# Attention stage: the rescaling of the running sums and the division by the softmax denominator move from the Vector engine to GpSimd

A Trainium2 kernel in raw Bass, reviewed for correctness before it was run.

## The reference

~~~python
import numpy as np
import jax
import jax.numpy as jnp
def _softmax(x, axis=-1):
    return jax.nn.softmax(x, axis=axis)
def _gelu(x):
    return jax.nn.gelu(x, approximate=True)
def _silu(x):
    return jax.nn.silu(x)
def _sigmoid(x):
    return jax.nn.sigmoid(x)
def _layernorm(x, axis=-1, eps=1e-05):
    m = jnp.mean(x, axis=axis, keepdims=True)
    v = jnp.var(x, axis=axis, keepdims=True)
    return (x - m) / jnp.sqrt(v + eps)
def _scatter_add(tgt, idx, src, axis=0):
    return tgt.at[idx].add(src)
def _segment_sum(src, seg, n):
    return jax.ops.segment_sum(src, seg, n)
kernel_name = 'mk_gnn_resnorm_d4_gnn_r8_872fdf'
def setup_inputs(seed: int=0):
    np.random.seed(seed)
    _w = jnp.asarray
    def _rec_inputs():
        import jax
        import jax.numpy as jnp
        _gk = jax.random.key(seed)
        x = -7.329e-05 + 0.9999 * jax.random.normal(jax.random.fold_in(_gk, 1), (1250, 1024), jnp.float32)
        _s = jax.random.randint(jax.random.fold_in(_gk, 2), (10000,), 0, 1250, jnp.int32)
        _d = jax.random.randint(jax.random.fold_in(_gk, 3), (10000,), 0, 1250, jnp.int32)
        _loop = jnp.arange(1250, dtype=jnp.int32)
        src = jnp.concatenate([_s, _d, _loop])
        dst = jnp.concatenate([_d, _s, _loop])
        _o = jnp.argsort(dst, stable=True)
        src = src[_o]
        dst = dst[_o]
        edge_weight = -0.000130211 + 0.031236 * jax.random.normal(jax.random.fold_in(_gk, 13), (21250,), jnp.float32)
        return (x, src, dst, edge_weight)
    x, src, dst, edge_weight = _rec_inputs()
    def _L0_gnn_setup():
        import jax, jax.numpy as jnp
        import numpy as np
        INDIM = 1024
        OUTDIM = 1024
        NNZ = 8192
        N = 6250
        key = jax.random.key(seed)
        k1, k2, k3, k4, k5 = jax.random.split(key, 5)
        x = jax.random.normal(k1, (N, INDIM), dtype=jnp.float32)
        stdv = np.sqrt(6.0 / (INDIM + OUTDIM))
        nnz_weight = jax.random.uniform(k2, (NNZ,), dtype=jnp.float32, minval=-stdv, maxval=stdv)
        bias = jax.random.normal(k3, (OUTDIM,), dtype=jnp.float32) * 0.02
        row = jax.random.randint(k4, (NNZ,), 0, OUTDIM, dtype=jnp.int64)
        col = jax.random.randint(k5, (NNZ,), 0, INDIM, dtype=jnp.int64)
        edge_index = jnp.stack([row, col])
        return {'x': x, 'nnz_weight': nnz_weight, 'bias': bias, 'edge_index': edge_index}
    _L0_gnn_all = _L0_gnn_setup()
    _L0_gnn_in = {k: v for k, v in _L0_gnn_all.items() if k in ('bias',)}
    del _L0_gnn_all
    def _L1_gnn_setup():
        import jax, jax.numpy as jnp
        import numpy as np
        N = 2500
        E = 40000
        IN = 1024
        HID = 256
        H = 4
        D = HID // H
        OUT = 1024
        EPS = 1e-06
        NEG_SLOPE = 0.2
        key = jax.random.key(seed)
        ks = jax.random.split(key, 8)
        x = jax.random.normal(ks[0], (N, IN), dtype=jnp.float32)
        edge_index = jax.random.randint(ks[1], (2, E), 0, N, dtype=jnp.int64)
        s = 0.02
        return {'x': x, 'edge_index': edge_index, 'rms_w': jnp.ones((IN,), dtype=jnp.float32), 'W_down': jax.random.normal(ks[2], (IN, HID), dtype=jnp.float32) * s, 'Wl': jax.random.normal(ks[3], (HID, HID), dtype=jnp.float32) * s, 'Wr': jax.random.normal(ks[4], (HID, HID), dtype=jnp.float32) * s, 'att': jax.random.normal(ks[5], (H, D), dtype=jnp.float32) * s, 'W_up': jax.random.normal(ks[6], (HID, OUT), dtype=jnp.float32) * s}
    _L1_gnn_all = _L1_gnn_setup()
    _L1_gnn_in = {k: v for k, v in _L1_gnn_all.items() if k in ('rms_w', 'W_down', 'Wl', 'Wr', 'att', 'W_up')}
    del _L1_gnn_all
    def _L2_gnn_setup():
        import jax, jax.numpy as jnp
        import numpy as np
        N_NODES = 1250
        N_EDGES = 20000
        DIM = 1024
        key = jax.random.key(seed)
        k1, k2, k3 = jax.random.split(key, 3)
        x = jax.random.normal(k1, (N_NODES, DIM), dtype=jnp.float32)
        edge_index = jax.random.randint(k2, (2, N_EDGES), 0, N_NODES, dtype=jnp.int64)
        W = jax.random.normal(k3, (DIM, DIM), dtype=jnp.float32) * (1.0 / np.sqrt(DIM))
        b = jnp.zeros((DIM,), dtype=jnp.float32)
        return {'x': x, 'edge_index': edge_index, 'W': W, 'b': b}
    _L2_gnn_all = _L2_gnn_setup()
    _L2_gnn_in = {k: v for k, v in _L2_gnn_all.items() if k in ('W', 'b')}
    del _L2_gnn_all
    def _L3_gnn_setup():
        import jax, jax.numpy as jnp
        import numpy as np
        N_NODES = 3125
        N_EDGES = 50000
        D = 1024
        def _sage_layer(h, edge_src, edge_dst, deg_inv, W_self, W_neigh, b):
            msg = h[edge_src]
            agg = jax.ops.segment_sum(msg, edge_dst, num_segments=h.shape[0])
            mean = agg * deg_inv[:, None]
            return h @ W_self + mean @ W_neigh + b
        key = jax.random.key(seed)
        ks = jax.random.split(key, 8)
        s = 1.0 / np.sqrt(D)
        return {'x': jax.random.normal(ks[0], (N_NODES, D), dtype=jnp.float32), 'edge_src': jax.random.randint(ks[1], (N_EDGES,), 0, N_NODES, dtype=jnp.int32), 'edge_dst': jax.random.randint(ks[2], (N_EDGES,), 0, N_NODES, dtype=jnp.int32), 'W_self0': jax.random.normal(ks[3], (D, D), dtype=jnp.float32) * s, 'W_neigh0': jax.random.normal(ks[4], (D, D), dtype=jnp.float32) * s, 'b0': jnp.zeros((D,), dtype=jnp.float32), 'W_self1': jax.random.normal(ks[5], (D, D), dtype=jnp.float32) * s, 'W_neigh1': jax.random.normal(ks[6], (D, D), dtype=jnp.float32) * s, 'b1': jnp.zeros((D,), dtype=jnp.float32)}
    _L3_gnn_all = _L3_gnn_setup()
    _L3_gnn_in = {k: v for k, v in _L3_gnn_all.items() if k in ('W_self0', 'W_neigh0', 'b0', 'W_self1', 'W_neigh1', 'b1')}
    del _L3_gnn_all
    return {'x': x, 'src': src, 'dst': dst, 'edge_weight': edge_weight, 'L0_gnn_bias': _L0_gnn_in['bias'], 'L1_gnn_rms_w': _L1_gnn_in['rms_w'], 'L1_gnn_W_down': _L1_gnn_in['W_down'], 'L1_gnn_Wl': _L1_gnn_in['Wl'], 'L1_gnn_Wr': _L1_gnn_in['Wr'], 'L1_gnn_att': _L1_gnn_in['att'], 'L1_gnn_W_up': _L1_gnn_in['W_up'], 'L2_gnn_W': _L2_gnn_in['W'], 'L2_gnn_b': _L2_gnn_in['b'], 'L3_gnn_W_self0': _L3_gnn_in['W_self0'], 'L3_gnn_W_neigh0': _L3_gnn_in['W_neigh0'], 'L3_gnn_b0': _L3_gnn_in['b0'], 'L3_gnn_W_self1': _L3_gnn_in['W_self1'], 'L3_gnn_W_neigh1': _L3_gnn_in['W_neigh1'], 'L3_gnn_b1': _L3_gnn_in['b1']}
def reference(x, src, dst, edge_weight, L0_gnn_bias, L1_gnn_rms_w, L1_gnn_W_down, L1_gnn_Wl, L1_gnn_Wr, L1_gnn_att, L1_gnn_W_up, L2_gnn_W, L2_gnn_b, L3_gnn_W_self0, L3_gnn_W_neigh0, L3_gnn_b0, L3_gnn_W_self1, L3_gnn_W_neigh1, L3_gnn_b1):
    import jax
    import jax.numpy as jnp
    def _L0_gnn_ref(x, nnz_weight, bias, edge_index):
        import jax, jax.numpy as jnp
        import numpy as np
        INDIM = 1024
        OUTDIM = 1024
        NNZ = 8192
        N = 6250
        row, col = (edge_index[0], edge_index[1])
        W = jnp.zeros((OUTDIM, INDIM), dtype=nnz_weight.dtype).at[row, col].add(nnz_weight)
        return x @ W.T + bias
    def _L1_gnn_ref(x, edge_index, rms_w, W_down, Wl, Wr, att, W_up):
        import jax, jax.numpy as jnp
        import numpy as np
        N = 2500
        E = 40000
        IN = 1024
        HID = 256
        H = 4
        D = HID // H
        OUT = 1024
        EPS = 1e-06
        NEG_SLOPE = 0.2
        n = x.shape[0]
        ms = jnp.mean(jnp.square(x), axis=-1, keepdims=True)
        x = x * jax.lax.rsqrt(ms + EPS) * rms_w
        x = x @ W_down
        loop = jnp.arange(n, dtype=edge_index.dtype)
        src = jnp.concatenate([edge_index[0], loop])
        dst = jnp.concatenate([edge_index[1], loop])
        xl = (x @ Wl).reshape(n, H, D)
        xr = (x @ Wr).reshape(n, H, D)
        msg = xl[src] + xr[dst]
        act = jnp.where(msg > 0, msg, NEG_SLOPE * msg)
        e = jnp.einsum('ehd,hd->eh', act, att)
        m = jax.ops.segment_max(e, dst, num_segments=n)
        p = jnp.exp(e - m[dst])
        denom = jax.ops.segment_sum(p, dst, num_segments=n)
        alpha = p / (denom[dst] + 1e-16)
        out = jax.ops.segment_sum(alpha[..., None] * xl[src], dst, num_segments=n)
        out = out.reshape(n, HID)
        return out @ W_up
    def _L2_gnn_ref(x, edge_index, W, b):
        import jax, jax.numpy as jnp
        import numpy as np
        N_NODES = 1250
        N_EDGES = 20000
        DIM = 1024
        n = x.shape[0]
        loops = jnp.arange(n, dtype=edge_index.dtype)
        src = jnp.concatenate([edge_index[0], loops])
        dst = jnp.concatenate([edge_index[1], loops])
        deg = jax.ops.segment_sum(jnp.ones_like(dst, dtype=x.dtype), dst, num_segments=n)
        dinv = jnp.where(deg > 0, jax.lax.rsqrt(deg), jnp.zeros_like(deg))
        norm = dinv[src] * dinv[dst]
        h = x @ W
        msg = h[src] * norm[:, None]
        out = jax.ops.segment_sum(msg, dst, num_segments=n) + b
        return jax.nn.relu(out)
    def _L3_gnn_ref(x, edge_src, edge_dst, W_self0, W_neigh0, b0, W_self1, W_neigh1, b1):
        import jax, jax.numpy as jnp
        import numpy as np
        N_NODES = 3125
        N_EDGES = 50000
        D = 1024
        def _sage_layer(h, edge_src, edge_dst, deg_inv, W_self, W_neigh, b):
            msg = h[edge_src]
            agg = jax.ops.segment_sum(msg, edge_dst, num_segments=h.shape[0])
            mean = agg * deg_inv[:, None]
            return h @ W_self + mean @ W_neigh + b
        N = x.shape[0]
        deg = jax.ops.segment_sum(jnp.ones_like(edge_dst, dtype=x.dtype), edge_dst, num_segments=N)
        deg_inv = 1.0 / jnp.maximum(deg, 1.0)
        h = jax.nn.relu(_sage_layer(x, edge_src, edge_dst, deg_inv, W_self0, W_neigh0, b0))
        out = _sage_layer(h, edge_src, edge_dst, deg_inv, W_self1, W_neigh1, b1)
        return out
    edge_index = jnp.stack([src, dst])
    x = _layernorm(x + _L0_gnn_ref(x, edge_weight, L0_gnn_bias, edge_index), axis=-1)
    x = _layernorm(x + _L1_gnn_ref(x, edge_index, L1_gnn_rms_w, L1_gnn_W_down, L1_gnn_Wl, L1_gnn_Wr, L1_gnn_att, L1_gnn_W_up), axis=-1)
    x = _layernorm(x + _L2_gnn_ref(x, edge_index, L2_gnn_W, L2_gnn_b), axis=-1)
    x = _layernorm(x + _L3_gnn_ref(x, src, dst, L3_gnn_W_self0, L3_gnn_W_neigh0, L3_gnn_b0, L3_gnn_W_self1, L3_gnn_W_neigh1, L3_gnn_b1), axis=-1)
    return x
_drawn_inputs = setup_inputs
def setup_inputs(seed=0):
    import zlib
    import numpy as np
    out = dict(_drawn_inputs(seed))
    spreads = {'L1_gnn_rms_w': (1.0, 0.6),
     'L2_gnn_b': (0.0, 0.1),
     'L3_gnn_b0': (0.0, 0.1),
     'L3_gnn_b1': (0.0, 0.1)}
    factors = {'L1_gnn_W_down': 3.25,
     'L1_gnn_Wl': 3.272,
     'L1_gnn_Wr': 8.0,
     'L1_gnn_att': 8.0,
     'L1_gnn_W_up': 3.268}
    for name, (base, spread) in spreads.items():
        noise = np.random.default_rng([zlib.crc32(name.encode()), seed]).standard_normal(out[name].shape)
        drawn = base * np.exp(spread * noise) if base else spread * noise
        out[name] = jnp.asarray(drawn.astype(out[name].dtype))
    for name, factor in factors.items():
        out[name] = (out[name] * factor).astype(out[name].dtype)
    return out
~~~

## The kernel before

This version passed the check below.

Parts that the change does not touch are left out, as marked.

~~~python
from contextlib import ExitStack
import concourse.bass as bass
from concourse import mybir
DT = mybir.dt
F32, F32R, I32 = DT.float32, DT.float32r, DT.int32
ALU = mybir.AluOpType
ACT = mybir.ActivationFunctionType
AX = mybir.AxisListType
P = 128
NODES, EDGES = 1250, 21250
FEAT, HID, HEADS = 1024, 256, 4
HEAD_DIM = HID // HEADS
BLOCKS = -(-NODES // P)
ROWS = BLOCKS * P
KB = FEAT // P
HALF = 512
PART = P // 2
QUAD = HALF // P
PAIR = 2 * P
SUB = 55
SUBS = -(-NODES // SUB)
SUB_TILES = 8
WINDOW = SUB_TILES * P
GROUP = 32
ROW_GROUPS = 6
FINE = 8
ROW_FINES = GROUP // FINE * ROW_GROUPS
ROW_EDGES = GROUP * ROW_GROUPS
ROUNDS = -(-P * ROW_EDGES // WINDOW)
EDGES_HELD = (ROUNDS + 1) * WINDOW + P * ROW_EDGES
CELL = 11
CELL_VIEW = 2 * P
CELL_COLS = CELL * BLOCKS
BATCH = 4
BATCHES = -(-NODES // (CELL * BATCH))
CELLS = BATCH * BATCHES
WEIGHT_BATCHES = -(-FEAT // (CELL * BATCH))
CLEARED_BY_POOL = WEIGHT_BATCHES // 2
CELL_ROUNDS = -(-P * ROW_EDGES // CELL_VIEW)
FIELDS = 3
KH = HID // P
QUADS = SUB_TILES // QUAD
FAR_EDGE = 32768.0
NO_NODE = 4 * ROWS
EPS = 1e-5
RMS_EPS = 1e-6
SLOPE = 0.2
BOUND = 40.0
BIG_ROOT = 2.0 ** 50
class Memory:
    def __init__(self, nc, ctx, stage):
        self.nc, self.ctx, self.stage, self.named, self.gathered = nc, ctx, stage, [], []
    def sb(self, name, shape, dtype=F32, side=None):
        return self.ctx.enter_context(self.nc.sbuf_tensor(f"{self.stage}_{name}", shape, dtype, side=side))
    def ps(self, name, shape):
        return self.ctx.enter_context(self.nc.psum_tensor(f"{self.stage}_{name}", shape, F32))
    def sem(self, name):
        self.named.append(self.ctx.enter_context(self.nc.semaphore(f"{self.stage}_{name}")))
# ... lines 59 to 206 left out
def build_graph(nc, g, edge_fields, wt_d, w_hi, w_lo, xt_first, xt_d):
    COUNT_LAG = 1
# ... lines 209 to 444 left out
class WeightSplit:
    def __init__(self, m, name, dram, width, blocks=KB, scale=None):
        self.dram, self.width, self.blocks, self.scale = dram, width, blocks, scale
        self.slots = blocks
        self.hi = m.sb(f"{name}_hi", [P, blocks, width], F32R)
        self.lo = m.sb(f"{name}_lo", [P, blocks, width], F32R)
        self.raw = m.sb(f"{name}_raw", [P, self.slots, width])
        self.raw_ready = m.sems(f"{name}_raw_ready", self.slots)
        self.raw_free = m.sem(f"{name}_raw_free")
        self.hi_ready = m.sem(f"{name}_hi_ready")
    def load(self, sp):
        for k in range(self.blocks):
            if k >= self.slots:
                sp.wait_ge(self.raw_free, k - self.slots + 1)
            sp.dma_start(self.raw[:, k % self.slots, :], self.dram[k * P:(k + 1) * P, :])\
                .then_inc(self.raw_ready[k % self.slots], 16)
    def high(self, act, nc, blocks=None):
        for k in blocks or range(self.blocks):
            act.wait_ge(self.raw_ready[k % self.slots], 16 * (k // self.slots + 1))
            scale = 1.0 if self.scale is None else self.scale[:, k:k + 1]
            nc.scalar.activation(self.hi[:, k, :], self.raw[:, k % self.slots, :], ACT.Copy, scale=scale)\
                .then_inc(self.hi_ready, 1)
    def low(self, dve, nc):
        for k in range(self.blocks):
            dve.wait_ge(self.hi_ready, k + 1)
            scale = 1.0 if self.scale is None else self.scale[:, k:k + 1]
            nc.vector.scalar_tensor_tensor(out=self.lo[:, k, :], in0=self.raw[:, k % self.slots, :], scalar=scale,
                                           in1=self.hi[:, k, :].bitcast(F32), op0=ALU.mult,
                                           op1=ALU.subtract).then_inc(self.raw_free, 1)
# ... lines 474 to 485 left out
class Norm:
# ... lines 487 to 495 left out
    def program(self, dve, nc, out, x, n):
# ... lines 497 to 500 left out
        dve.wait_ge(self.std_ready, n)
        nc.vector.reciprocal(self.rstd[:, :], self.rstd[:, :])
        dve.drain()
        return nc.vector.tensor_scalar(out, x, self.mean_var[:, 0:1], self.rstd[:, :], ALU.subtract,
                                       ALU.mult)
def front_stage(nc, g, io, w_hi, w_lo, xt_first, x1_d, xl_d, xr_d, loop_d, best, summed, first_src, first_got,
                dst_wide):
    EARLY, CLEAR = BLOCKS - 3, 4
    LAST_ROW, OWN_ROWS = (BLOCKS - 1) * P, 56
    with ExitStack() as ctx:
# ... lines 511 to 536 left out
        sub_i = m.sb("sub_i", [P, SUBS], I32)
        lower = m.sb("lower", [P, 1])
        held_row = m.sb("held_row", [P, 2])
        att = m.sb("att", [P, KH])
# ... lines 541 to 564 left out
        block = m.block()
        def own_messages(engine, first, end, heads):
            for h in heads:
                own_xl = bass.AP(xl_d.tensor, first * SUB * HID + h * HEAD_DIM,
                                 [[HID, OWN_ROWS], [SUB * HID, end - first], [1, HEAD_DIM]])
                engine.dma_start(summed[0:OWN_ROWS, first:end, h, 0:HEAD_DIM], own_xl).then_inc(g["own_loaded"], 16)
        def own_scores(engine, first, end, nodes=PART):
            for t in range(2):
                scores = bass.AP(loop_d.tensor, first * SUB * HEADS + t * KH,
                                 [[HEADS, nodes], [SUB * HEADS, end - first], [1, KH]])
                engine.dma_start(best[t * PART:t * PART + nodes, first:end, :], scores)\
                    .then_inc(g["own_loaded"], 16)
        def last_scores(engine, t):
            for j in range(LAST_ROW // SUB, SUBS):
                first = max(j * SUB, LAST_ROW)
                end = min(j * SUB + PART, first + 16 * ((ROWS - first) // 16))
                engine.dma_start(best[t * PART + first - j * SUB:t * PART + end - j * SUB, j, :],
                                 loop_score[first - LAST_ROW:end - LAST_ROW, (BLOCKS - 1) % 2, t * KH:(t + 1) * KH])\
                    .then_inc(s["last_scored"], 16)
        def messages_stored(engine, tiles):
            for u in range(2):
                engine.wait_ge(xl_stored[u], 16 * ((tiles + 1 - u) // 2))
        def scores_stored(engine, tiles):
            for u in range(2):
                engine.wait_ge(xr_stored[u], 48 * ((tiles + 1 - u) // 2))
        @block.sync
        def _(sp):
# ... lines 592 to 659 left out
            for u in range(2):
                sp.wait_ge(y_stored[u], 16 * (BLOCKS // 2))
        @block.gpsimd
        def _(pool):
            pool.iota(node_i[:, :], pattern=[[SUB, SUBS]], base=0, channel_multiplier=1).then_inc(s["counted_up"], 1)
# ... lines 665 to 808 left out
        def _(dve):
# ... lines 810 to 831 left out
            def scale_down(tile):
                u = tile % 2
                dve.wait_ge(s["squared"], tile + 1)
                nc.vector.reciprocal(rms[:, u, 1:2], rms[:, u, 1:2])
                dve.drain()
                dve.wait_ge(s["down_whole"], tile + 1)
                if tile >= 1:
                    dve.wait_ge(s["down_turned"], tile)
                nc.vector.tensor_scalar(down[:, :], down_ps[:, :], rms[:, u, 1:2], None, ALU.mult)\
                    .then_inc(s["down_ready"], 1)
            def take_turned(tile):
# ... lines 843 to 868 left out
            def begin_ranges():
# ... lines 870 to 876 left out
                dve.drain()
                nc.vector.tensor_scalar(sub_nodes[:, 1, :], sub_nodes[:, 0, :], float(SUB - 1), None, ALU.add)
                nc.vector.tensor_scalar(starts[:, 1, :], starts[:, 0, :], float(FINE), None, ALU.add)
                dve.drain()
                nc.vector.tensor_scalar(starts[:, 0, :], starts[:, 0, :], -1.0, FAR_EDGE, ALU.mult, ALU.add)
                dve.drain()
            def number_nodes():
# ... lines 884 to 886 left out
                nc.vector.tensor_copy(g["node"][:, :], node_i[:, :])
                nc.vector.tensor_scalar(lower[:, :], row[:, :], float(PART), -float(PART), ALU.is_ge, ALU.mult)
                nc.vector.tensor_scalar(g["part_sign"][:, 0:1], row[:, :], float(PART), -1.0, ALU.is_lt, ALU.mult)
                nc.vector.tensor_scalar(g["part_sign"][:, 1:2], row[:, :], float(PART), -1.0, ALU.is_ge, ALU.mult)
                dve.drain()
                nc.vector.tensor_scalar(g["node"][:, :], g["node"][:, :], lower[:, :], 1.0, ALU.add, ALU.add)
                nc.vector.tensor_scalar(held_row[:, 0:1], row[:, :], lower[:, :], None, ALU.add)
                dve.drain()
                nc.vector.tensor_scalar(held_row[:, 1:2], held_row[:, 0:1], float(SUB), None, ALU.is_lt)
                dve.drain()
                nc.vector.tensor_scalar(g["node"][:, :], g["node"][:, :], held_row[:, 1:2], -1.0, ALU.mult, ALU.add)
                dve.drain()
                nc.vector.tensor_scalar(g["far_node"][:, :], g["node"][:, :], -BIG_ROOT, None, ALU.mult)
                dve.wait_ge(s["att_loaded"], 16)
                for h in range(HEADS):
                    k, r = h // 2, h % 2 * PART
                    nc.vector.tensor_copy(g["att_rows"][r:r + PART, k, HEADS + h:HEADS + h + 1], att[r:r + PART, k:k + 1])
            def limit_edges():
# ... lines 905 to 910 left out
                nc.vector.tensor_scalar(edge_limits[:, 0:SUBS], edge_limits[:, 0:SUBS],
                                        float(P * ROW_EDGES - FINE), None, ALU.min)
                dve.drain()
                nc.vector.tensor_tensor(edge_limits[:, SUBS:], edge_limits[:, SUBS:], edge_limits[:, 0:SUBS],
# ... lines 915 to 920 left out
                dve.drain()
                nc.vector.tensor_scalar(rounds[:, :], rounds[:, :], 1.0, None, ALU.max)
                dve.drain()
                nc.vector.tensor_copy(g["rounds"][:, 1:2], rounds[:, :])
# ... lines 925 to 931 left out
            for tile in range(BLOCKS + 2):
# ... lines 933 to 967 left out
                if tile == CLEAR:
                    nc.vector.memset(best[:, :, :], 0.0)
                    nc.vector.memset(summed[:, :, :, :], 1.0).then_inc(s["best_clear"], 1)
def attention_stage(nc, g, src_d, dst_d, xl_d, xr_d, best, summed, x1_d, mixed_d, fetched, first_src, first_got,
                    dst_wide):
    UNITS = QUADS * KH
    LAST = SUBS * UNITS
    RAWS = len(fetched.raw)
    FETCH_VISITS, SPLIT_VISITS = (4, 4, 5, 5, 6, 9, 12, 15, 18, 21), (5, 6, 8, 9, 11, 12, 14, 15, 17, 18)
    GOT = 7
    STORE_LAG, AHEAD_VISIT, AHEAD_NEEDS = 5, 17, -(-len(fetched.mixed) * P // SUB)
    rounds = nc.values_load(g["rounds"][0:1, 1:2], min_val=1, max_val=ROUNDS)
    with nc.Fori(0, rounds) as again, ExitStack() as ctx:
        m = Memory(nc, ctx, "attention")
        def slots(name, shape, dtype=F32, n=2):
            return [m.sb(f"{name}{s}", shape, dtype) for s in range(n)]
        src = [first_src] + slots("src", [P, SUB_TILES], I32)
        dst = slots("dst", [P, SUB_TILES], I32, 4)
        wide = [dst_wide, m.sb("dst_wide1", [P, WINDOW], I32)]
        xr = slots("xr", [P, HID], F32R, 3)
        got = [first_got] + slots("got", [P, QUAD, HID], F32, GOT - 1)
        hot_t = slots("hot_t", [P, WINDOW], F32R, 3)
        scaled = slots("scaled", [P, HALF])
        bent = slots("bent", [P, HALF], F32, 3)
        far = slots("far", [P, WINDOW], F32, 3)
        score_rows = m.sb("score_rows", [P, HALF], F32R)
        unit_max = slots("unit_max", [P, QUADS, KH])
        new_best = slots("new_best", [P, KH], F32R)
        fall = slots("fall", [P, KH])
        shift = slots("shift", [P, P + 2 * HEADS], F32R)
        shifted_rows = m.sb("shifted_rows", [P, HALF])
        clamped = m.sb("clamped", [P, QUAD, QUADS * HEADS])
        keep = slots("keep", [SUB, HEADS])
        hot = slots("hot", [P, SUB_TILES + 1, SUB])
        weighted = slots("weighted", [P, SUB_TILES, HEADS, HEAD_DIM + 1])
        inverse = m.sb("inverse", [SUB, HEADS])
        mixed = slots("mixed", [SUB, HID])
        nothing = m.sb("nothing", [ROWS - SUB * SUBS, HEAD_DIM])
        message_ps = [m.ps(f"message_ps{s}", [P, HALF]) for s in range(2)]
        spread_ps = [m.ps(f"spread_ps{s}", [P, HALF]) for s in range(2)]
        row_ps = [m.ps(f"row_ps{s}", [P, HALF]) for s in range(2)]
        mix_ps = [m.ps(f"mix_ps{s}", [P, HALF]) for s in range(2)]
        cleared, nothing_made, nothing_stored = (m.sem(n) for n in "cleared nothing_made nothing_stored".split())
        src_ready, dst_ready, xr_ready, raw_ready = (
            m.sems(f"{n}_ready", k) for n, k in (("src", 3), ("dst", 4), ("xr", 3), ("raw", RAWS)))
        w_high_ready, w_low_ready, next_src, next_loaded, ahead_loaded = (
            m.sem(n) for n in "w_high_ready w_low_ready next_src next_loaded ahead_loaded".split())
        wide_ready = m.sems("wide_ready")
        got_ready = m.sems("got_ready", GOT)
        next_got = m.sem("next_got")
        m.gathered = got_ready + [next_got]
        hot_t_ready, message_ready, scaled_ready, bent_ready, scored, rows_ready, far_ready, spread_out, maxed = (
            m.sem(n) for n in
            "hot_t_ready message_ready scaled_ready bent_ready scored rows_ready far_ready spread_out maxed".split())
        fall_ready, shift_ready, shifted, shifted_out, turned, clamp_ready, exp_ready, keep_ready, hot_ready = (
            m.sem(n) for n in
            "fall_ready shift_ready shifted shifted_out turned clamp_ready exp_ready keep_ready hot_ready".split())
        weighed, mixed_in, out_ready = (m.sem(n) for n in "weighed mixed_in out_ready".split())
        best_found, lowered, summed_up, guarded, inverted = (
            m.sem(n) for n in "best_found lowered summed_up guarded inverted".split())
        ahead_turned, ahead_high, ahead_low, up_ahead = (
            m.sem(n) for n in "ahead_turned ahead_high ahead_low up_ahead".split())
        ahead_hi, ahead_lo, first_x, norm = xr[2], xr[0], fetched.x[0], Norm(m)
        AHEAD_LOADS = 16 * (len(fetched.x) + len(fetched.mixed))
        mixed_stored = m.sems("mixed_stored")
        block = m.block(gpsimd_works=True)
        def held(j, a):
            return got[(j * QUADS + a) % GOT]
        def gathered(j, a):
            n = j * QUADS + a
            if n == 0:
                return g["first_landed"], 16 * QUAD
            return got_ready[n % GOT], 16 * QUAD * (n // GOT + (1 if n % GOT else 0))
        def half_of(u):
            return u % QUADS, u // QUADS
        def pair_of(u):
            a, k = half_of(u)
            return 2 * (a * KH + k), 2 * (a * KH + k) + 2
        @block.sync
        def _(sp):
            def load(j):
                base = sp.value_load(g["edge_first"][0:1, j:j + 1], min_val=0, max_val=P * ROW_EDGES - FINE)
                edge = sp.snap(base + again * WINDOW, min_val=0, max_val=EDGES_HELD - WINDOW)
                window = bass.ds(edge, WINDOW)
                if j >= 3:
                    sp.wait_ge(*gathered(j - 3, QUADS - 1))
                if j >= 1:
                    sp.dma_start(src[j % 3][:, :], src_d[window].rearrange("(p t) -> p t", p=P))\
                        .then_inc(src_ready[j % 3], 16)
                if j >= 2:
                    sp.wait_ge(far_ready, j - 1)
                if j >= 1:
                    sp.dma_start(wide[j % 2][:, :], dst_d[window].partition_broadcast(P)).then_inc(wide_ready[j % 2], 16)
                if j >= 4:
                    sp.wait_ge(hot_ready, j - 3)
                sp.dma_start(dst[j % 4][:, :], dst_d[window].rearrange("(p t) -> p t", p=P))\
                    .then_inc(dst_ready[j % 4], 16)
                if j >= 3:
                    sp.wait_ge(shifted, j - 2)
                else:
# ... lines 1068 to 1085 left out
            def load_ahead():
                for t, tile in enumerate(fetched.x):
                    sp.dma_start(tile[:, :], rows(x1_d, t)).then_inc(ahead_loaded, 16)
                for b in range(2):
                    sp.wait_ge(mixed_stored[b], 16 * ((AHEAD_NEEDS + 1 - b) // 2))
                for t, tile in enumerate(fetched.mixed):
                    sp.dma_start(tile[:, :], rows(mixed_d, t)).then_inc(ahead_loaded, 16)
            def store(j):
                sp.wait_ge(out_ready, j + 1)
                sp.dma_start(mixed_d[j * SUB:(j + 1) * SUB, :], mixed[j % 2][:, :])\
                    .then_inc(mixed_stored[j % 2], 16)
            load(0)
            load(1)
            load(2)
            sp.wait_ge(nothing_made, 1)
            for h in range(HEADS):
                sp.dma_start(mixed_d[SUB * SUBS:ROWS, h * HEAD_DIM:(h + 1) * HEAD_DIM], nothing[:, :])\
                    .then_inc(nothing_stored, 16)
            for j in range(3, SUBS):
# ... lines 1105 to 1113 left out
            for j in range(SUBS - STORE_LAG, SUBS):
                store(j)
            sp.wait_ge(next_loaded, 16)
            sp.wait_ge(nothing_stored, 16 * HEADS)
            sp.wait_ge(ahead_loaded, 16 * (len(fetched.x) + len(fetched.mixed)))
            for r in range(RAWS):
                sp.wait_ge(raw_ready[r], 16 * (len(fetched.rows) // RAWS))
            for s in range(2):
                sp.wait_ge(mixed_stored[s], 16 * ((SUBS + 1 - s) // 2))
        @block.gpsimd
        def _(pool):
            for j in range(SUBS):
                s = j % 3
                if j >= 1:
                    pool.wait_ge(src_ready[s], 16 * (j // 3 + (1 if s else 0)))
                for a in range(QUADS):
                    n = j * QUADS + a
                    if n >= GOT:
                        pool.wait_ge(weighed, n - GOT + 1)
                    if n >= 1:
                        gather_half(nc, held(j, a), src[s], a, xl_d, got_ready[n % GOT])
            pool.wait_ge(next_src, 16)
            pool.wait_ge(weighed, (SUBS * QUADS - 1) // GOT * GOT + 1)
            gather_half(nc, first_got, first_src, 0, xl_d, next_got)
            pool.wait_ge(next_got, 16 * QUAD)
        @block.tensor
        def _(pe):
            def messages(i):
                j, a, k, b = i // UNITS, i % UNITS // KH, i % KH, i % 2
                s = j % 3
                if i == 0:
                    pe.wait_ge(cleared, 1)
                if i % UNITS == 0 and j < 2:
                    pe.wait_ge(hot_t_ready, j + 1)
                if k == 0:
                    pe.wait_ge(*gathered(j, a))
                if i >= 2:
                    pe.wait_ge(bent_ready, i - 1)
                for t in range(QUAD):
                    nc.tensor.matmul(message_ps[b][:, t * P:(t + 1) * P], held(j, a)[:, t, k * P:(k + 1) * P],
                                     g["ident"][:, :], is_transpose=True, start=(t == 0), stop=False,
                                     skip_group_check=True)
                if i % UNITS == 0:
# ... lines 1157 to 1188 left out
            def mix(j, tiles):
                for t in tiles:
                    if t % QUAD == 0:
                        pe.wait_ge(weighed, QUADS * j + t // QUAD + 1)
                    last = nc.tensor.matmul(mix_ps[j % 2][0:2 * SUB, 0:HEADS * (HEAD_DIM + 1)],
                                            hot[j % 2][:, t:t + 2, :].rearrange("p t n -> p (t n)"),
                                            weighted[j % 2][:, t].rearrange("p h d -> p (h d)"), start=(t == 0),
# ... lines 1196 to 1198 left out
            def turn_ahead():
                pe.wait_ge(ahead_loaded, AHEAD_LOADS)
                pe.wait_ge(bent_ready, LAST)
                for k in range(KH):
                    last = nc.tensor.transpose(message_ps[0][:, k * P:(k + 1) * P],
                                               fetched.mixed[0][:, k * P:(k + 1) * P], g["ident"][:, :])
                last.then_inc(ahead_turned, 1)
            def multiply_ahead(k):
# ... lines 1207 to 1248 left out
        def _(act):
            load_table(nc, g, ACT.Exp)
            def mark_far(j):
                if j >= 1:
                    act.wait_ge(wide_ready[j % 2], 16 * ((j + 1) // 2))
                nc.scalar.activation(far[j % 3][:, :].rearrange("p (t e) -> p t e", e=P),
                                     wide[j % 2][:, :].rearrange("p (e t) -> p t e", e=P), ACT.Square,
                                     bias=g["far_node"][:, j:j + 1], scale=BIG_ROOT).then_inc(far_ready, 1)
            def find_nodes(j):
                act.wait_ge(far_ready, j + 1)
                nc.scalar.activation(hot_t[j % 3][:, :], far[j % 3][:, :], ACT.Relu, bias=g["one"][:, :],
                                     scale=-1.0 / BIG_ROOT ** 2).then_inc(hot_t_ready, 1)
            def scale(i):
                act.wait_ge(message_ready, i + 1)
                nc.scalar.activation(scaled[i % 2][:, :], message_ps[i % 2][:, :], ACT.Copy, scale=SLOPE)\
                    .then_inc(scaled_ready, 1)
            def take_rows(j):
                act.wait_ge(scored, (j + 1) * UNITS)
                nc.scalar.activation(score_rows[:, :], row_ps[j % 2][:, :], ACT.Copy).then_inc(rows_ready, 1)
            def keep_sums(j):
                b = j % 2
                by_part = keep[b][:, :].rearrange("p (k t) -> p t k", t=2)
                for part in range(2):
                    last = nc.scalar.activation(by_part[:, part, :], fall[b][part * PART:part * PART + SUB, :], ACT.Exp)
                last.then_inc(keep_ready, 1)
            def take_shifted(j):
                act.wait_ge(shifted, j + 1)
                nc.scalar.activation(shifted_rows[:, :], row_ps[j % 2][:, :], ACT.Copy).then_inc(shifted_out, 1)
            def exponentials(j):
                act.wait_ge(clamp_ready, j + 1)
                nc.scalar.activation(
                    weighted[j % 2][:, :, :, HEAD_DIM].rearrange("p (a t) h -> p t a h", t=QUAD),
                    clamped[:, :, :].rearrange("p t (a h) -> p t a h", a=QUADS), ACT.Exp).then_inc(exp_ready, 1)
            def high(n):
                k, columns = n // 2, slice(n % 2 * HALF, (n % 2 + 1) * HALF)
                act.wait_ge(raw_ready[k % RAWS], 16 * (k // RAWS + 1))
                nc.scalar.activation(fetched.hi[k][:, columns], fetched.raw[k % RAWS][:, columns], ACT.Copy)\
                    .then_inc(w_high_ready, 1)
            mark_far(0)
            find_nodes(0)
            for i in range(LAST + 2 * UNITS):
                j, q = i // UNITS, i % UNITS
                if q == 0 and 2 <= j <= SUBS + 1:
                    exponentials(j - 2)
# ... lines 1293 to 1311 left out
        def _(dve):
# ... lines 1313 to 1326 left out
            def take_best(j):
# ... lines 1328 to 1333 left out
                nc.vector.tensor_tensor(shift[b][:, HEADS:2 * HEADS].rearrange("p (k t) -> p k t", t=2),
                                        now.unsqueeze(2).to_broadcast([P, KH, 2]),
                                        g["part_sign"][:, :].unsqueeze(1).to_broadcast([P, KH, 2]), ALU.mult)\
                    .then_inc(shift_ready, 1)
                nc.vector.tensor_tensor(fall[b][:, :], best[:, j, :], now, ALU.subtract).then_inc(fall_ready, 1)
# ... lines 1339 to 1341 left out
            def find_edges(j):
                dve.wait_ge(dst_ready[j % 4], 16 * (j // 4 + 1))
                shape = [P, SUB_TILES, SUB]
                nc.vector.tensor_tensor(hot[j % 2][:, 0:SUB_TILES, :], g["iota"][:, j * SUB:(j + 1) * SUB].unsqueeze(1)
                                        .to_broadcast(shape), dst[j % 4][:, :].unsqueeze(2).to_broadcast(shape),
                                        ALU.is_equal).then_inc(hot_ready, 1)
            def clamp(j):
                dve.wait_ge(turned, j + 1)
                nc.vector.tensor_scalar(clamped[:, :, :], row_ps[j % 2][:, :].rearrange("p (t r) -> p t r", r=P)
                                        [:, :, 0:QUADS * HEADS], BOUND, None, ALU.min).then_inc(clamp_ready, 1)
            def weigh(j, half):
                b, tiles = j % 2, slice(half * QUAD, (half + 1) * QUAD)
                if half == 0:
                    dve.wait_ge(exp_ready, j + 1)
                nc.vector.tensor_tensor(weighted[b][:, tiles, :, 0:HEAD_DIM].rearrange("p t h d -> p (t h) d"),
                                        held(j, half)[:, :, :].rearrange("p t (h d) -> p (t h) d", h=HEADS),
                                        weighted[b][:, tiles, :, HEAD_DIM:].rearrange("p t h d -> p (t h) d")
                                        .to_broadcast([P, QUAD * HEADS, HEAD_DIM]), ALU.mult)\
                    .then_inc(weighed, 1)
            def finish(j):
                b = j % 2
                whole = summed[0:SUB, j]
                if j == SUBS - 1:
                    dve.wait_ge(keep_ready, j + 1)
                dve.wait_ge(mixed_in, j + 1)
                nc.vector.tensor_tensor(whole, whole, keep[b][:, :].unsqueeze(2)
                                        .to_broadcast([SUB, HEADS, HEAD_DIM + 1]), ALU.mult).then_inc(lowered, 1)
                dve.wait_ge(lowered, j + 1)
                nc.vector.tensor_tensor(whole, mix_ps[b][0:SUB, 0:HEADS * (HEAD_DIM + 1)]
                                        .rearrange("p (h d) -> p h d", h=HEADS), whole, ALU.add).then_inc(summed_up, 1)
                dve.wait_ge(summed_up, j + 1)
                nc.vector.tensor_scalar(inverse[:, :], whole[:, :, HEAD_DIM], 1e-16, None, ALU.add).then_inc(guarded, 1)
                dve.wait_ge(guarded, j + 1)
                nc.vector.reciprocal(inverse[:, :], inverse[:, :]).then_inc(inverted, 1)
                dve.wait_ge(inverted, j + 1)
                if j >= 2:
                    dve.wait_ge(mixed_stored[b], 16 * (j // 2))
                nc.vector.tensor_tensor(mixed[b][:, :].rearrange("p (h d) -> p h d", h=HEADS), whole[:, :, 0:HEAD_DIM],
                                        inverse[:, :].unsqueeze(2).to_broadcast([SUB, HEADS, HEAD_DIM]), ALU.mult)\
                    .then_inc(out_ready, 1)
            def low(n):
                k, columns = n // 2, slice(n % 2 * HALF, (n % 2 + 1) * HALF)
                dve.wait_ge(w_high_ready, n + 1)
                nc.vector.tensor_tensor(fetched.lo[k][:, columns], fetched.raw[k % RAWS][:, columns],
                                        fetched.hi[k][:, columns].bitcast(F32), ALU.subtract).then_inc(w_low_ready, 1)
            def finish_ahead():
                dve.wait_ge(ahead_loaded, AHEAD_LOADS)
                dve.wait_ge(up_ahead, 1)
                for a in range(2):
                    half = first_x[:, a * HALF:(a + 1) * HALF]
                    nc.vector.tensor_tensor(half, message_ps[a][:, :], half, ALU.add)
                dve.drain()
                for a in range(2):
                    nc.vector.bn_stats(norm.stats[:, a, :], first_x[:, a * HALF:(a + 1) * HALF])
                dve.drain()
                nc.vector.bn_aggr(norm.mean_var[:, :], norm.stats[:, :, :]).then_inc(norm.var_ready, 1)
            def normalise_ahead():
                dve.wait_ge(norm.std_ready, 1)
                nc.vector.reciprocal(norm.rstd[:, :], norm.rstd[:, :])
                dve.drain()
                nc.vector.tensor_scalar(first_x[:, :], first_x[:, :], norm.mean_var[:, 0:1], norm.rstd[:, :],
# ... lines 1403 to 1442 left out
class Fetched:
    def __init__(self, m, io):
# ... lines 1445 to 1449 left out
        self.x = [m.sb(f"x{t}", [P, FEAT], side="right") for t in range(2)]
        self.mixed = [m.sb(f"mixed{t}", [P, HID], side="right") for t in range(4)]
        self.rows = [rows(io["L1_gnn_W_up"], k) for k in range(KH)] + [rows(io["L2_gnn_W"], k) for k in range(KB)]
        self.hi = [t[:, :] for t in self.up_hi + self.w_hi]
        self.lo = [t[:, :] for t in self.up_lo + self.w_lo]
GCN, GCN_SUM, SELF, NEIGH, HIDDEN_SUM, SELF_NEXT, NEIGH_NEXT, LAST_SUM = range(8)
def layers_stage(nc, g, io, mixed_d, x1_d, x2_d, x3_d, self_d, hidden_d, out_d, fetched):
    DENSE, SUMS, TURNED = (GCN, SELF, NEIGH, SELF_NEXT, NEIGH_NEXT), (GCN_SUM, HIDDEN_SUM, LAST_SUM), (SELF, SELF_NEXT)
    PHASES, LAST = 8, BLOCKS - 1
    MIXED_SLOTS, UP_SLOTS, UP_AHEAD, MIXED_AHEAD = len(fetched.mixed), 3, 2, 3
    SPLIT, RAWS = len(fetched.w_hi), len(fetched.raw)
    WEIGHTS = {SELF: io["L3_gnn_W_self0"], NEIGH: io["L3_gnn_W_neigh0"], SELF_NEXT: io["L3_gnn_W_self1"],
               NEIGH_NEXT: io["L3_gnn_W_neigh1"]}
    STORED = {GCN: x2_d, GCN_SUM: x3_d, SELF: self_d, HIDDEN_SUM: hidden_d, SELF_NEXT: self_d, LAST_SUM: out_d}
    NORMED = (GCN, GCN_SUM, LAST_SUM)
    BIASES = {GCN_SUM: io["L2_gnn_b"], SELF: io["L3_gnn_b0"], SELF_NEXT: io["L3_gnn_b1"]}
    EVEN, ODD = range(0, BLOCKS, 2), range(1, BLOCKS, 2)
    SIDE_LOADS = ([(GCN_SUM, 0), (SELF, 0)] + [(HIDDEN_SUM, t) for t in EVEN] + [(SELF_NEXT, 0)]
                  + [(LAST_SUM, t) for t in EVEN])
    REST_LOADS = ([(GCN_SUM, t) for t in range(BLOCKS)] + [(HIDDEN_SUM, t) for t in ODD]
# ... lines 1470 to 1480 left out
    with ExitStack() as ctx:
# ... lines 1482 to 1488 left out
        raw = [t[:, :] for t in fetched.raw]
        x, mixed = fetched.x, fetched.mixed
        y = [m.sb(f"y{s}", [P, FEAT]) for s in range(2)]
        side = m.sb("side", [P, FEAT])
# ... lines 1493 to 1518 left out
        def normed_up(t):
            return (x[0] if t == 0 else y[t % 2])[:, :]
        def stored(engine, phase, t):
            o = output(phase, t)
            engine.wait_ge(y_stored[o % 2], 16 * (o // 2 + 1))
        block = m.block(gpsimd_works=True)
        @block.sync
        def _(sp):
            def load_mixed(t):
                sp.wait_ge(mixed_turned, t - MIXED_SLOTS + 1)
                sp.dma_start(mixed[t % MIXED_SLOTS][:, :], rows(mixed_d, t)).then_inc(mixed_ready[t % MIXED_SLOTS], 16)
            def load_up(t):
                if t >= UP_SLOTS:
# ... lines 1532 to 1584 left out
            for phase in range(1, PHASES):
# ... lines 1586 to 1602 left out
                if phase in TURNED:
# ... lines 1604 to 1606 left out
                    load_self(phase + 2, 1)
        @block.gpsimd
        def _(pool):
            def load_raw(r, rows_in):
# ... lines 1611 to 1646 left out
        def _(pe):
            def turn_mixed(t):
# ... lines 1649 to 1654 left out
                for k in range(KH):
                    last = nc.tensor.transpose(mixed_turn(t)[:, k * P:(k + 1) * P],
                                               mixed[t % MIXED_SLOTS][:, k * P:(k + 1) * P], g["ident"][:, :])
                last.then_inc(mixed_turned, 1)
            def multiply_up(t):
# ... lines 1660 to 1835 left out
        def _(dve):
# ... lines 1837 to 1905 left out
            def finish_sum(phase, t):
# ... lines 1907 to 1914 left out
                dve.wait_ge(multiplied, n + 1)
                nc.vector.scalar_tensor_tensor(out=out, in0=y_ps[n % 2][:, :], scalar=g["inverse"][:, t:t + 1],
                                               in1=own[:, :], op0=ALU.mult, op1=ALU.add).then_inc(y_ps_free, 1)
                dve.drain()
                dve.sem_inc(rest_free if t % 2 else side_free, 1)
                if phase == HIDDEN_SUM:
                    nc.vector.tensor_scalar(out, out, 0.0, None, ALU.max).then_inc(y_ready, 1)
                else:
                    normalise(phase, t, out)
            def finish_last():
# ... lines 1925 to 1927 left out
                for h in range(2):
                    columns = slice(h * HALF, (h + 1) * HALF)
                    dve.wait_ge(half_summed, h + 1)
                    nc.vector.scalar_tensor_tensor(out=out[:, columns], in0=y_ps[n % 2][:, columns],
                                                   scalar=g["inverse"][:, LAST:LAST + 1], in1=rest[:, columns],
                                                   op0=ALU.mult, op1=ALU.add)
                    dve.drain()
# ... lines 1935 to 1937 left out
                dve.wait_ge(norm.std_ready, number)
                nc.vector.reciprocal(norm.rstd[:, :], norm.rstd[:, :])
                dve.drain()
                for h in range(2):
# ... lines 1942 to 1988 left out
def graph_layers(nc, io, out):
    def dram(name, shape):
        return nc.dram_tensor(name, shape, F32, kind="Internal").ap()
# ... lines 1992 to 2055 left out
def kernel(**inputs):
# ... lines 2057 to 2084 left out
    io = {n: nc.dram_tensor(f"in_{n}", a.shape, mybir.dt.from_np(a.dtype), kind="ExternalInput").ap()
          for n, a in arrays.items()}
    out = nc.dram_tensor("out", (ROWS, FEAT), F32, kind="ExternalOutput").ap()
# ... lines 2088 to 2091 left out
~~~

## The change

The change takes two elementwise products per 55-node window off the busy Vector queue. These are the scaling of `summed` by `keep`, and the product of the message sums with the reciprocal denominators that fills `mixed`. GpSimd runs them between its gathers, the scaling four windows behind and the division five, and the Vector engine keeps both for the last window so that the tail stays short. `inverse` becomes double-buffered, and new waits on `lowered` and `out_ready` guard the reuse of `keep` and `inverse`.

~~~diff
--- before.py
+++ after.py
@@ -999,9 +999,9 @@
         clamped = m.sb("clamped", [P, QUAD, QUADS * HEADS])
         keep = slots("keep", [SUB, HEADS])
         hot = slots("hot", [P, SUB_TILES + 1, SUB])
         weighted = slots("weighted", [P, SUB_TILES, HEADS, HEAD_DIM + 1])
-        inverse = m.sb("inverse", [SUB, HEADS])
+        inverse = slots("inverse", [SUB, HEADS])
         mixed = slots("mixed", [SUB, HID])
         nothing = m.sb("nothing", [ROWS - SUB * SUBS, HEAD_DIM])
         message_ps = [m.ps(f"message_ps{s}", [P, HALF]) for s in range(2)]
         spread_ps = [m.ps(f"spread_ps{s}", [P, HALF]) for s in range(2)]
@@ -1042,8 +1042,21 @@
             return u % QUADS, u // QUADS
         def pair_of(u):
             a, k = half_of(u)
             return 2 * (a * KH + k), 2 * (a * KH + k) + 2
+        def lower(engine, queue, j):
+            whole = summed[0:SUB, j]
+            queue.wait_ge(keep_ready, j + 1)
+            engine.tensor_tensor(whole, whole, keep[j % 2][:, :].unsqueeze(2)
+                                 .to_broadcast([SUB, HEADS, HEAD_DIM + 1]), ALU.mult).then_inc(lowered, 1)
+        def divide(engine, queue, j):
+            b = j % 2
+            queue.wait_ge(inverted, j + 1)
+            if j >= 2:
+                queue.wait_ge(mixed_stored[b], 16 * (j // 2))
+            engine.tensor_tensor(mixed[b][:, :].rearrange("p (h d) -> p h d", h=HEADS), summed[0:SUB, j, :, 0:HEAD_DIM],
+                                 inverse[b][:, :].unsqueeze(2).to_broadcast([SUB, HEADS, HEAD_DIM]), ALU.mult)\
+                .then_inc(out_ready, 1)
         @block.sync
         def _(sp):
             def load(j):
                 base = sp.value_load(g["edge_first"][0:1, j:j + 1], min_val=0, max_val=P * ROW_EDGES - FINE)
@@ -1131,8 +1144,16 @@
                     if n >= GOT:
                         pool.wait_ge(weighed, n - GOT + 1)
                     if n >= 1:
                         gather_half(nc, held(j, a), src[s], a, xl_d, got_ready[n % GOT])
+                    if a == 0 and j >= 4:
+                        lower(nc.gpsimd, pool, j - 4)
+                    if a == 1 and j >= 5:
+                        divide(nc.gpsimd, pool, j - 5)
+            for j in range(SUBS - 5, SUBS - 1):
+                if j > SUBS - 5:
+                    lower(nc.gpsimd, pool, j)
+                divide(nc.gpsimd, pool, j)
             pool.wait_ge(next_src, 16)
             pool.wait_ge(weighed, (SUBS * QUADS - 1) // GOT * GOT + 1)
             gather_half(nc, first_got, first_src, 0, xl_d, next_got)
             pool.wait_ge(next_got, 16 * QUAD)
@@ -1267,8 +1288,10 @@
                 nc.scalar.activation(score_rows[:, :], row_ps[j % 2][:, :], ACT.Copy).then_inc(rows_ready, 1)
             def keep_sums(j):
                 b = j % 2
                 by_part = keep[b][:, :].rearrange("p (k t) -> p t k", t=2)
+                if j >= 2:
+                    act.wait_ge(lowered, j - 1)
                 for part in range(2):
                     last = nc.scalar.activation(by_part[:, part, :], fall[b][part * PART:part * PART + SUB, :], ACT.Exp)
                 last.then_inc(keep_ready, 1)
             def take_shifted(j):
@@ -1361,25 +1384,21 @@
             def finish(j):
                 b = j % 2
                 whole = summed[0:SUB, j]
                 if j == SUBS - 1:
-                    dve.wait_ge(keep_ready, j + 1)
+                    lower(nc.vector, dve, j)
                 dve.wait_ge(mixed_in, j + 1)
-                nc.vector.tensor_tensor(whole, whole, keep[b][:, :].unsqueeze(2)
-                                        .to_broadcast([SUB, HEADS, HEAD_DIM + 1]), ALU.mult).then_inc(lowered, 1)
                 dve.wait_ge(lowered, j + 1)
                 nc.vector.tensor_tensor(whole, mix_ps[b][0:SUB, 0:HEADS * (HEAD_DIM + 1)]
                                         .rearrange("p (h d) -> p h d", h=HEADS), whole, ALU.add).then_inc(summed_up, 1)
                 dve.wait_ge(summed_up, j + 1)
-                nc.vector.tensor_scalar(inverse[:, :], whole[:, :, HEAD_DIM], 1e-16, None, ALU.add).then_inc(guarded, 1)
+                if 2 <= j:
+                    dve.wait_ge(out_ready, j - 1)
+                nc.vector.tensor_scalar(inverse[b][:, :], whole[:, :, HEAD_DIM], 1e-16, None, ALU.add).then_inc(guarded, 1)
                 dve.wait_ge(guarded, j + 1)
-                nc.vector.reciprocal(inverse[:, :], inverse[:, :]).then_inc(inverted, 1)
-                dve.wait_ge(inverted, j + 1)
-                if j >= 2:
-                    dve.wait_ge(mixed_stored[b], 16 * (j // 2))
-                nc.vector.tensor_tensor(mixed[b][:, :].rearrange("p (h d) -> p h d", h=HEADS), whole[:, :, 0:HEAD_DIM],
-                                        inverse[:, :].unsqueeze(2).to_broadcast([SUB, HEADS, HEAD_DIM]), ALU.mult)\
-                    .then_inc(out_ready, 1)
+                nc.vector.reciprocal(inverse[b][:, :], inverse[b][:, :]).then_inc(inverted, 1)
+                if j == SUBS - 1:
+                    divide(nc.vector, dve, j)
             def low(n):
                 k, columns = n // 2, slice(n % 2 * HALF, (n % 2 + 1) * HALF)
                 dve.wait_ge(w_high_ready, n + 1)
                 nc.vector.tensor_tensor(fetched.lo[k][:, columns], fetched.raw[k % RAWS][:, columns],
~~~

## The check

The check is the build for the chip, then a run in the instruction-level simulator with its race detector on. The run must end, and the outputs must be finite and agree with the reference within bounds. The ways it can end:

A. it passes
B. a data race: two accesses to the same memory (SBUF, PSUM or DRAM) that nothing orders, a PSUM bank conflict among them
C. a semaphore race: a wait that different increments can meet, or an increment or clear that is not ordered with a wait and can change what the wait sees
D. deadlock or hang: instructions wait on each other for ever, whether the build finds the cycle, the simulator stops, or the run times out
E. NaN or inf turns up in an output or on the way
F. wrong values: finite, but they differ from the reference by more than the check allows
G. a read of memory that was never written or still holds another tile's data, or an access out of bounds
H. the build refuses the kernel: no space, an operand or instruction that the hardware rules do not allow, or a check of the builder such as low-precision accumulation
I. the chip stops the program with an error

## The review, before the run

The constants are SUBS = 23, QUADS = 2, UNITS = 4 and GOT = 7. In the main loop Pool runs `lower` for windows 0..18 and `divide` for 0..17. The tail loop over 18..21 adds `lower` 19..21 and `divide` 18..21. The Vector engine runs both for window 22. Each window is therefore lowered once and divided once, and `lowered` and `out_ready` both end at 23.

**Data ordering**
- `summed[0:SUB, j]`: Pool scales it, and DVE adds after `dve.wait_ge(lowered, j + 1)`. DVE itself waits on `summed_up` and `guarded`, and Pool's `divide` waits on `inverted`. Safe.
- First contents of `summed`: Pool reaches them through `keep_ready`, which follows `fall_ready` from `take_best`. That step needs the front stage's `best` loads, of which those of `own_scores` share `own_loaded` with the `summed` loads. The wait is not shown, but it should cover both.
- `keep[b]`: ACT rewrites it after `act.wait_ge(lowered, j - 1)`, so `lower(j-2)` is done. Safe.
- `inverse[b]`: DVE rewrites it after `dve.wait_ge(out_ready, j - 1)`, so `divide(j-2)` is done. Safe.
- `mixed[b]`: `queue.wait_ge(mixed_stored[b], 16 * (j // 2))` covers the store of j-2. For j = 22 it is 176, the eleven even stores 0..20. Safe.
- `mix_ps` is still read only by DVE, so GpSimd touches no PSUM.

**Progress**
- Pool at (j, 0) waits for `weighed >= 2j-6`, which is `weigh(j-4, 1)`, and then for `keep_ready >= j-3`. At (j, 1) it waits for `weigh(j-3, 0)` and `finish(j-5)`. All of these belong to earlier windows than the one whose gather is being issued.
- `finish(j-4)` needs `lower(j-4)`, which follows `src_ready` of window j. SP's `load(j)` depends only on older work, provided that `load(j)` precedes `store(j-5)` in the hidden loop. The opposite order would be a cycle, since `divide(j-5)` comes after Pool's wait for window j. Load first is the likelier order.
- The tail moves on: `lower(21)` needs `divide(20)`, `finish(20)` and `store(18)`, none of which waits on the `lower` or `divide` of window 21 or 22.

**Semaphores with two producers**
- `lowered`: Pool gives increments 1..22 and DVE gives the 23rd. DVE passed `lowered >= 22` in `finish(21)` before it runs `lower(22)`, so the order is fixed. ACT's largest wait is 21. Safe.
- `out_ready`: Pool gives one each for windows 0..21, and DVE gives one for window 22. Before its increment, DVE has waited only for `out_ready >= 21` (`j - 1` with j = 22), which covers `divide(20)`. Its other waits in `finish(22)` are `keep_ready >= 23`, `mixed_in >= 23`, `lowered >= 23`, its own `summed_up`, `guarded` and `inverted`, and `mixed_stored[0] >= 176`. None of them follows `divide(21)`. `lowered` reaches 22 from `lower(21)`, which Pool issues before `divide(21)`, and `mixed_stored[0]` covers only even windows.
- With the count at 21, either Pool's `divide(21)` or DVE's `divide(22)` can make it 22. SP's `store(21)` waits with `sp.wait_ge(out_ready, j + 1)`, which is 22, and then reads `mixed[1]`. If DVE's increment arrives first, SP stores `mixed[1]` before Pool has written it.
- Before the change all 23 increments came from one in-order queue, so the count named the window. In normal timing Pool finishes first and the values would be right, but nothing in the code enforces that.

The least trusted place is this handover of `out_ready` at windows 21 and 22. A DVE wait for `out_ready >= 22` before the last division, or a separate semaphore, would close it.

**Build and numerics**
- The second `inverse` slot adds 16 bytes per partition. SBUF looks tight, but this is small.
- The Pool operands are fp32 SBUF tiles with the same shapes and broadcasts as before, all starting at partition 0.
- The arithmetic is the same two products, with no new NaN source and no new read of unwritten bytes.

Chances: A 15%, B 5%, C 67%, D 7%, E 1%, F 1%, G 1%, H 2%, I 1%.
Forecast: C

## The result

The version failed with a semaphore race.

~~~text
SemaphoreRace: DVE (I-7884) increments semaphore 107:attention_out_ready from 22 to 23 and is not ordered after SP (I-4297)'s wait for it >= 22, which can be met by Pool (I-5020) (incremented it to 22) and also by this update: on hardware the wait may pass after either.
~~~

## The repair

A later version passed the same check. Against the failing version:

~~~diff
--- before.py
+++ after.py
@@ -1379,30 +1379,32 @@
                 nc.vector.tensor_tensor(weighted[b][:, tiles, :, 0:HEAD_DIM].rearrange("p t h d -> p (t h) d"),
                                         held(j, half)[:, :, :].rearrange("p t (h d) -> p (t h) d", h=HEADS),
                                         weighted[b][:, tiles, :, HEAD_DIM:].rearrange("p t h d -> p (t h) d")
                                         .to_broadcast([P, QUAD * HEADS, HEAD_DIM]), ALU.mult)\
                     .then_inc(weighed, 1)
             def finish(j):
                 b = j % 2
                 whole = summed[0:SUB, j]
                 if j == SUBS - 1:
+                    dve.wait_ge(lowered, j)
                     lower(nc.vector, dve, j)
                 dve.wait_ge(mixed_in, j + 1)
                 dve.wait_ge(lowered, j + 1)
                 nc.vector.tensor_tensor(whole, mix_ps[b][0:SUB, 0:HEADS * (HEAD_DIM + 1)]
                                         .rearrange("p (h d) -> p h d", h=HEADS), whole, ALU.add).then_inc(summed_up, 1)
                 dve.wait_ge(summed_up, j + 1)
                 if 2 <= j:
                     dve.wait_ge(out_ready, j - 1)
                 nc.vector.tensor_scalar(inverse[b][:, :], whole[:, :, HEAD_DIM], 1e-16, None, ALU.add).then_inc(guarded, 1)
                 dve.wait_ge(guarded, j + 1)
                 nc.vector.reciprocal(inverse[b][:, :], inverse[b][:, :]).then_inc(inverted, 1)
                 if j == SUBS - 1:
+                    dve.wait_ge(out_ready, j)
                     divide(nc.vector, dve, j)
             def low(n):
                 k, columns = n // 2, slice(n % 2 * HALF, (n % 2 + 1) * HALF)
                 dve.wait_ge(w_high_ready, n + 1)
                 nc.vector.tensor_tensor(fetched.lo[k][:, columns], fetched.raw[k % RAWS][:, columns],
                                         fetched.hi[k][:, columns].bitcast(F32), ALU.subtract).then_inc(w_low_ready, 1)
             def finish_ahead():
                 dve.wait_ge(ahead_loaded, AHEAD_LOADS)
                 dve.wait_ge(up_ahead, 1)
~~~

## Which parts matter

Each of these was run through the same check:

- only the part of the repair at lines 1388 to 1388 (from `lower(nc.vector, dve, j)`) of the failing version: failed with a semaphore race, as before
- only the part of the repair at lines 1400 to 1400 (from `divide(nc.vector, dve, j)`) of the failing version: passed the check

## Why

**The cause.** The change gives `out_ready` two producers. `divide` ends in `.then_inc(out_ready, 1)` and now runs on two queues. Pool calls `divide(nc.gpsimd, pool, j - 5)` in its main loop and `divide(nc.gpsimd, pool, j)` in its tail. The Vector engine calls `divide(nc.vector, dve, j)` under `if j == SUBS - 1:`.

**The count.** SUBS is 23. Pool divides windows 0 to 17 in the main loop, for j from 5 to 22, and windows 18 to 21 in the tail. That makes 22 increments in one in-order queue. DVE divides window 22 and adds one more. The consumer is SP's `store(j)`, which reads `sp.wait_ge(out_ready, j + 1)` and then stores `mixed[j % 2]`. It takes the count as the name of a window: 22 should mean that window 21 is in `mixed[1]`.

**What DVE waits for before its increment**, in `finish(22)`:
- `lower` waits for `keep_ready` 23, and DVE then waits for `mixed_in` 23 and `lowered` 23.
- It waits for its own `summed_up` and `guarded`.
- `dve.wait_ge(out_ready, j - 1)` is a wait for 21, which covers Pool's divisions only up to `divide(20)`.
- Inside `divide` it waits for `inverted` 23, which is its own increment, and for `mixed_stored[0]` at 16 * 11 = 176. That covers the eleven even windows 0 to 20.

None of these follows Pool's `divide(21)`. Pool's `lower(21)` stands before `divide(21)` in the tail, so a high `lowered` says nothing about the division. With the count at 21, either `divide(21)` on Pool or `divide(22)` on DVE may raise it to 22.

**How the message arises.** In the simulated run Pool came first: its I-5020 made the count 22, and DVE's I-7884 took it from 22 to 23. In the code shown, the only SP wait for 22 on `out_ready` is the one in `store(21)`. The tool found no order between that wait and DVE's update, which could have met the same wait. It reported that on hardware the wait may pass after either.

**The repair.** The added `dve.wait_ge(out_ready, j)` before `divide(nc.vector, dve, j)` is a wait for 22, since j is 22 there. DVE contributes nothing to the count before that point, so only Pool's 22 increments can meet it. Window 21 is therefore in `mixed[1]` before DVE's increment can happen, and a count of 22 again proves it. This cures the fault, because it adds the missing order between the two producers. It makes no cycle: Pool's `divide(21)` needs `inverted` 22, which DVE gives in `finish(21)`, and `mixed_stored[1]` at 160, which ends with the store of window 19.

The runs of parts agree. This line alone passed the check.

The other added line, `dve.wait_ge(lowered, j)` before `lower(nc.vector, dve, j)`, has nothing to do with the failure. Alone it left the same semaphore race. It is also redundant: in `finish(21)`, the preceding window in the same queue, DVE already ran `dve.wait_ge(lowered, j + 1)`, which is a wait for 22.

**What is not settled.** No run shows DVE overtaking Pool or a wrong output. A separate semaphore for DVE's division, with `store(22)` waiting on it, would also remove the shared count, but that was not run.

## On a chip

By the code it could do harm: if DVE's last division completed before Pool's `divide(21)`, SP could store `mixed[1]` before Pool had finished writing it, so rows 1155 to 1209 of `mixed_d` could hold values of window 19. The architecture page of the Trainium skill says that engines run in parallel and synchronise only through semaphores, so nothing but timing keeps Pool first. The simulated run had Pool first, and no chip run is shown.

## The review in hindsight

The review forecast C and named the same semaphore, wait and pair of engines as the tool. The deciding step was to treat each semaphore with two producers separately and list what DVE waits for before its increment: "Before its increment, DVE has waited only for `out_ready >= 21`". It then found that no other wait follows `divide(21)`, and matched the open count to `store(21)`'s wait for 22.

The same method cleared `lowered`, where DVE had already waited for 22 in `finish(21)`. The runs of parts bear this out: the extra `lowered` wait changed nothing, and the `out_ready` wait alone passed. The first repair the review proposed, a DVE wait for `out_ready >= 22` before the last division, is the line that cured it.

Its remark that Pool finishes first in normal timing also fits the message, in which Pool made the count 22. The progress argument rested on an order of `load` and `store` in lines left out, and the review marked it as such. No real flaw stands out.

## What to carry to other kernels

When work that increments a counting semaphore is split between two engines, the count no longer names the item unless each producer's increment is ordered after all earlier ones. At every handover, take the value just before the second producer's increment and check that this producer has waited for that value, or for something that follows it. A wait one lower, placed there to protect a buffer, can leave the race open: here 21 failed and 22 passed. Check each shared semaphore on its own, since `lowered` was already ordered by an earlier wait while `out_ready` was not.
